# A change to a kernel

A Trainium2 kernel in raw Bass. Each change is traced through the code before it is run; then its result is given, and at the end why.

## The inputs

From the reference program:

~~~python
kernel_name = 'mk_recurrent_d1_jaxref_r8_bffde0'
_drawn_inputs = setup_inputs
def setup_inputs(seed: int=0):
    np.random.seed(seed)
    _w = jnp.asarray
    def _L0_attn_setup():
        import jax, jax.numpy as jnp
        import numpy as np
        from jax.scipy.special import logsumexp
        B, L, E = (2, 128, 128)
        H, D = (8, 64)
        N_ITERS = 20
        key = jax.random.key(seed)
        ks = jax.random.split(key, 5)
        s_in = 1.0 / np.sqrt(E)
        s_out = 1.0 / np.sqrt(H * D)
        return {'x': jax.random.normal(ks[0], (B, L, E), jnp.float32), 'Wq': jax.random.normal(ks[1], (E, H * D), jnp.float32) * s_in, 'bq': jnp.zeros((H * D,), jnp.float32), 'Wk': jax.random.normal(ks[2], (E, H * D), jnp.float32) * s_in, 'bk': jnp.zeros((H * D,), jnp.float32), 'Wv': jax.random.normal(ks[3], (E, H * D), jnp.float32) * s_in, 'bv': jnp.zeros((H * D,), jnp.float32), 'Wo': jax.random.normal(ks[4], (H * D, E), jnp.float32) * s_out, 'bo': jnp.zeros((E,), jnp.float32)}
    _L0_attn_in = _L0_attn_setup()
    def _L0_ffn_setup():
        import jax, jax.numpy as jnp
        import numpy as np
        B, N, D = (4, 256, 128)
        SPARSITY = 0.01
        key = jax.random.key(seed)
        k1, k2, k3 = jax.random.split(key, 3)
        x = jax.random.normal(k1, (B, N, D), dtype=jnp.float32)
        spatial = jax.random.normal(k2, (D, D), dtype=jnp.float32) * 0.02
        freq = jnp.fft.fft(spatial, axis=-1)
        k = int(D * SPARSITY)
        mag = jnp.abs(freq)
        kth = jax.lax.top_k(mag, k)[0][:, -1:]
        w_sparse = jnp.where(mag >= kth, freq, 0.0 + 0j)
        bias = jax.random.normal(k3, (D,), dtype=jnp.float32) * 0.01
        return {'x': x, 'w_freq_real': jnp.real(w_sparse).astype(jnp.float32), 'w_freq_imag': jnp.imag(w_sparse).astype(jnp.float32), 'bias': bias}
    _L0_ffn_in = _L0_ffn_setup()
    _d = {'L0_attn_x': _L0_attn_in['x'], 'L0_attn_Wq': _L0_attn_in['Wq'], 'L0_attn_bq': _L0_attn_in['bq'], 'L0_attn_Wk': _L0_attn_in['Wk'], 'L0_attn_bk': _L0_attn_in['bk'], 'L0_attn_Wv': _L0_attn_in['Wv'], 'L0_attn_bv': _L0_attn_in['bv'], 'L0_attn_Wo': _L0_attn_in['Wo'], 'L0_attn_bo': _L0_attn_in['bo'], 'L0_ffn_w_freq_real': _L0_ffn_in['w_freq_real'], 'L0_ffn_w_freq_imag': _L0_ffn_in['w_freq_imag'], 'L0_ffn_bias': _L0_ffn_in['bias']}
    _x0 = _d['L0_attn_x']
    _d['L0_attn_x'] = jax.random.normal(jax.random.fold_in(jax.random.key(seed), 1), (2, 1024, 128), dtype=_x0.dtype)
    del _x0
    return _d
def setup_inputs(seed=0):
    import zlib
    import numpy as np
    out = dict(_drawn_inputs(seed))
    spreads = {'L0_attn_bq': (0.0, 0.8),
     'L0_attn_bk': (0.0, 0.8),
     'L0_attn_bv': (0.0, 0.342),
     'L0_attn_bo': (0.0, 0.351)}
    factors = {'L0_ffn_bias': 8.0}
    for name, (base, spread) in spreads.items():
        noise = np.random.default_rng([zlib.crc32(name.encode()), seed]).standard_normal(out[name].shape)
        drawn = base * np.exp(spread * noise) if base else spread * noise
        out[name] = jnp.asarray(drawn.astype(out[name].dtype))
    for name, factor in factors.items():
        out[name] = (out[name] * factor).astype(out[name].dtype)
    return out
~~~

## The kernel

This version passes the check below. Parts that the changes do not touch are left out, as marked.

~~~python
from contextlib import ExitStack
import math
import concourse.bass as bass
from concourse import mybir
F32 = mybir.dt.float32
F16 = mybir.dt.float16
BF16 = mybir.dt.bfloat16
ACT = mybir.ActivationFunctionType
ALU = mybir.AluOpType
AX = mybir.AxisListType
P = 128
B, L, E = 2, 1024, 128
H, D = 8, 64
NT = L // P
NM = B * H
ITERS = 20
HALF = ITERS // 2
EPS = 1e-5
SCALE = 1.0 / math.sqrt(D)
SHIFT = 14 * math.log(2.0)
G = 4
GW = P // G
HALF_L = L // 2
# ... lines 24 to 197 stand in the diff
        def sem(name):
            return ctx.enter_context(nc.semaphore(name))
        k_jp = [sb(f"k_jp{s}", [P, NT, 2, L], F16) for s in range(3)]
        k_ip = [sb(f"k_ip{s}", [P, 2, NT, L], F16) for s in range(3)]
        q_main, q_ext = sb("q_main", [P, L], F16), sb("q_ext", [P, L], F16)
        k_main, k_ext = sb("k_main", [P, L], F16), sb("k_ext", [P, L], F16)
# ... lines 204 to 207 left out
        ident = sb("ident", [P, P], F16)
        neg_max = sb("neg_max", [P, NT], F16)
        ps_mv = {r: ctx.enter_context(nc.psum_tensor(f"ps_{r}", [P, 512], F32)) for r in "XY"}
        ps_log = [ctx.enter_context(nc.psum_tensor(f"ps_log{i}", [P, 2, 512], F32)) for i in range(2)]
        ps_row = ctx.enter_context(nc.psum_tensor("ps_row", [P, 2, 512], F32))
        init, ident_zero = sem("init"), sem("ident_zero")
        qk_in, v_in, o_out = sem("qk_in"), sem("v_in"), sem("o_out")
        mv_done = {r: sem(f"mv_done_{r}") for r in "XY"}
        chain = {r: sem(f"chain_{r}") for r in "XY"}
        vec_ready = {r: sem(f"vec_ready_{r}") for r in "XY"}
        log_ready, rows_done = sem("log_ready"), sem("rows_done")
        max_step, neg_ready, bias_ready = sem("max_step"), sem("neg_ready"), sem("bias_ready")
        row_ps, row_ready = sem("row_ps"), sem("row_ready")
        turned = sem("turned")
        exp_done, lo_done = sem("exp_done"), sem("lo_done")
        v0_exp, v0_step, v0_ready = sem("v0_exp"), sem("v0_step"), sem("v0_ready")
# ... lines 224 to 229 stand in the diff
        e_step, e_out, e_written = sem("e_step"), sem("e_out"), sem("e_written")
        block = ctx.enter_context(nc.Block())
        def o_stage(s):
            return k_ip[s][:, 0, 0, :].bitcast(F32)
        def k_stage(s, buf):
# ... lines 235 to 240 stand in the diff
        spare = spare[:, 3 * B * L:]
        e_wo, e_bo = spare[:, 0:H // 2 * E].rearrange("p (c e) -> p c e", e=E), spare[:, H // 2 * E:H // 2 * E + E]
        e_oT = spare[:, H // 2 * E + E:H // 2 * E + E + 2 * 512].rearrange("p (b n) -> p b n", b=2)
        e_id = spare[:, H // 2 * E + E + 2 * 512:H // 2 * E + E + 2 * 512 + P]
# ... lines 245 to 253 left out
        def vec3(s, side):
            return vec[s, side][:, :].rearrange("p (t c) -> p t c", c=3)
# ... lines 256 to 259 left out
        def slot(m_mod):
            return m_mod % 3
        def count(role, R, it, half):
            first = 2 * HALF * (R - 1) if role == "X" else 2 * HALF * R
            return first + 2 * it + half
        def role_slot(role, s):
            return slot(s + 2) if role == "X" else slot(s)
        def wait(eng, semaphore, value):
# ... lines 268 to 274 stand in the diff
                for c in range(3):
                    one_round(t * 3 + (2 + c), (2 + c) % 3, True, True, True, True)
            one_round(14, 14 % 3, True, True, True, True)
# ... lines 278 to 281 left out
        def _(pe):
            def product(role, R, s, it, half):
                n = count(role, R, it, half)
                ms = role_slot(role, s)
                wait(pe, vec_ready[role], n)
                if isinstance(it, int) and it == 0 and half == 0:
                    if role == "X":
# ... lines 289 to 295 stand in the diff
                for pair in range(NT // 2):
                    for h in range(2):
                        for odd in range(2):
                            t = 2 * pair + odd
                            k = k_jp[ms][:, t, h, :] if half == 0 else k_ip[ms][:, h, t, :]
                            for run in range(2):
# ... lines 302 to 304 left out
                                g = GW * (2 * odd + run)
                                last = nc.tensor.matmul(ps_mv[role][g:g + 3, :], w[:, t, :], moving,
                                                        start=(pair == 0 and h == 0), stop=(pair == NT // 2 - 1 and h == 1))
# ... lines 308 to 322 stand in the diff
                    last = nc.tensor.matmul(ps_log[buf][:, f, :], k_ext[0:A_ROW + 1, bass.ts(t, P)], q_ext[0:A_ROW + 1, cols],
                                            start=False, stop=True)
                last.then_inc(log_ready, 1)
            def shifts_as_row(m):
                pe.wait_ge(neg_ready, (NT + 1) * m + 1)
                for t in range(NT):
                    last = nc.tensor.matmul(ps_row[A_ROW:A_ROW + 1, t // 4, (t % 4) * P:(t % 4 + 1) * P], neg_max[:, t:t + 1],
                                            ident[:, :], start=True, stop=True)
                last.then_inc(row_ps, 1)
# ... lines 332 to 356 left out
            def heads_times_wo(u):
# ... lines 358 to 360 left out
                    pe.wait_ge(e_read, c_out - 1)
                for i, (t, c) in enumerate(UNITS[u]):
                    alone = u >= EARLY
# ... lines 364 to 370 stand in the diff
                    for half in range(2):
                        if has_x:
                            product("X", R, s, it, half)
                        after(2 * half)
                        if has_y:
                            product("Y", R, s, it, half)
                        after(2 * half + 1)
# ... lines 378 to 406 left out
            for u in (EARLY, EARLY + 1):
                turn_heads(u)
            for u in (EARLY, EARLY + 1):
# ... lines 410 to 418 stand in the diff
                dve.wait_ge(semaphore, n + 1)
                return nc.vector.tensor_tensor(v[:, :, 2], v[:, :, 1], bf[:, :, 1], ALU.subtract)
            def factor(role, R, s, it, half):
# ... lines 422 to 435 left out
                nc.vector.reduce_sum(v[:, :, 1], tiles[:, 0, :, 0:6], axis=AX.X).then_inc(chain[role], 1)
                dve.wait_ge(chain[role], done + 4)
                nc.vector.reciprocal(v[:, :, 0], v[:, :, 1]).then_inc(chain[role], 1)
                dve.wait_ge(chain[role], done + 5)
                split(ms, side, chain[role], done + 5).then_inc(vec_ready[role], 1)
            def row_max(m, s, t, buf):
# ... lines 442 to 448 stand in the diff
                dve.wait_ge(log_ready, 2 * NT * m + NT + t + 1)
                nc.vector.reduce_max(maxima(s, col), ps_log[buf][:, :, :], axis=AX.XY).then_inc(max_step, 1)
                dve.wait_ge(max_step, NT * m + t + 1)
                nc.vector.tensor_scalar(neg_max[:, col], maxima(s, col), -1.0, None, ALU.mult).then_inc(neg_ready, 1)
                dve.wait_ge(neg_ready, (NT + 1) * m + t + 2)
                nc.vector.tensor_scalar(maxima(s, col), neg_max[:, col], SCALE, SHIFT, ALU.mult, ALU.add).then_inc(bias_ready, 1)
# ... lines 455 to 474 left out
            def one_round(R, s, has_x, has_y, builds, finishes):
                m = R + 1
                def step(it, after=lambda slot_no: None):
                    for half in range(2):
                        if has_x:
                            factor("X", R, s, it, half)
                        after(2 * half)
                        if has_y:
                            factor("Y", R, s, it, half)
                        after(2 * half + 1)
# ... lines 485 to 497 left out
                if builds:
# ... lines 499 to 501 left out
                    dve.wait_ge(v0_exp, m + 1)
                    split(slot(s + 1), "v", v0_step, m).then_inc(v0_ready, 1)
                elif has_y:
                    with dve.Fori(BUILD_IT, HALF) as it:
                        step(it)
                elif has_x:
# ... lines 508 to 513 stand in the diff
        @block.scalar
        def _(act):
            def exponentials(m, s, t, buf):
# ... lines 517 to 534 stand in the diff
                    for c in range(2):
                        act.wait_ge(w_step, 2 * (R - 2) + c + 1)
                        nc.scalar.activation(vals_bf[:, c, :], vals[:, :], ACT.Copy).then_inc(w_copied, 1)
                if not builds:
                    if has_x and not has_y:
# ... lines 540 to 559 stand in the diff
                                    base=0, pattern=[[-1, P]], channel_multiplier=1).then_inc(init, 1)
            def values_and_output(R, ms):
                pool.wait_ge(vec_ready["X"], 2 * HALF * (R - 1))
# ... lines 563 to 575 left out
            def one_round(R, s, has_x, has_y, builds, finishes):
                if isinstance(R, int) and R == NM:
                    pool.wait_ge(av_mm, 4 * STORED)
                    pool.wait_ge(o_out, 16 * STORED)
                    nc.gpsimd.memset(e_id, 0.0).then_inc(e_ident, 1)
                    pool.wait_ge(e_ident, 1)
                    nc.gpsimd.affine_select(out=e_id, in_=e_id, compare_op=ALU.not_equal, fill=1.0,
                                            base=0, pattern=[[-1, P]], channel_multiplier=1).then_inc(e_ident, 1)
                if finishes:
                    values_and_output(R, slot(s + 1))
                if builds:
                    k = k_jp[slot(s + 1)]
                    with pool.Fori(0, NT // 2) as i:
                        for j in range(2):
                            t = i * 2 + j
                            pool.wait_ge(exp_done, 2 * NT * (R + 1) + 2 * t + 2)
# ... lines 592 to 608 stand in the diff
                    sp.dma_start(vals[:, :].unsqueeze(1),
                                 v_dram[bass.ds(R - 1, 1)].rearrange("m p t d -> p m (t d)")).then_inc(v_in, 16)
                if finishes and R - 2 < STORED:
                    sp.wait_ge(o_ready, R - 1)
                    o = o_stage(slot(s + 1))
                    sp.dma_start(o_dram[bass.ds(R - 2, 1)].rearrange("m p t d -> p m (t d)"), o.unsqueeze(1)).then_inc(o_out, 16)
                if R == NM - 1:
                    sp.wait_ge(o_out, 16 * STORED)
# ... lines 617 to 634 stand in the diff
                sp.wait_ge(e_out, c + 1)
# ... lines 636 to 647 stand in the diff
    q_hi, q_lo, k_hi, k_lo = (scratch(n, [NM, D, L], F16) for n in ("q_hi", "q_lo", "k_hi", "k_lo"))
# ... lines 649 to 658 stand in the diff
    import numpy as _np
    import concourse.bacc as _bacc
    from concourse import mybir as _mybir
# ... lines 662 to 664 left out
    turn = 2.0 * _np.pi * (_np.outer(_np.arange(E), _np.arange(E)) % E) / E
# ... lines 666 to 672 left out
~~~

## The check

Each version is built for the chip and then run in the instruction-level simulator with its race detector on. The run must end, and the outputs must be finite and agree with the reference within bounds. A version can fail by a data race, a semaphore race, a deadlock, NaN or inf, wrong values, a read of memory that it has not written, or a refusal by the build. The simulator fills memory that was never written with NaN and refuses most reads of bytes that still belong to an earlier tile.

## Change 1, to the kernel above

~~~diff
--- before.py
+++ after.py
@@ -24,174 +24,7 @@
 A_ROW = D
 def high_halves(ap):
     return ap.bitcast(BF16)[:, 1::2]
-def prologue(nc, x, wq, bq, wk, bk, wv, bv, w_re, w_im, f_bias, dft_cos, dft_sin, q_hi, q_lo, k_hi, k_lo, v_dram, g_dram):
-    T = B * NT
-    with ExitStack() as ctx:
-        def sb(name, shape, dt=F32):
-            return ctx.enter_context(nc.sbuf_tensor(name, shape, dt))
-        def sem(name):
-            return ctx.enter_context(nc.semaphore(name))
-        x_sb = sb("p_x", [P, T, E])
-        sq = sb("p_sq", [P, T, E])
-        xT = sb("p_xT", [P, B * L])
-        wq_sb, wk_sb, wv_sb = sb("p_wq", [P, H * D]), sb("p_wk", [P, H * D]), sb("p_wv", [P, H * D])
-        bq_sb, bk_sb = sb("p_bq", [P, H // 2]), sb("p_bk", [P, H // 2])
-        bv_sb, fb_sb = sb("p_bv", [P, H * D]), sb("p_fb", [P, E])
-        wr, wi = sb("p_wr", [P, P]), sb("p_wi", [P, P])
-        dc, ds_ = sb("p_dc", [P, P]), sb("p_ds", [P, P])
-        neg_ds = sb("p_nds", [P, P])
-        ar, ai = sb("p_ar", [P, P]), sb("p_ai", [P, P])
-        meff = sb("p_meff", [P, P])
-        ident = sb("p_id", [P, P])
-        mean, var, rstd = sb("p_mean", [P, T]), sb("p_var", [P, T]), sb("p_rstd", [P, T])
-        eps = sb("p_eps", [P, 1])
-        hi = {n: sb(f"p_{n}h", [P, H // 2, B * L], F16) for n in "qk"}
-        lo = {n: sb(f"p_{n}l", [P, H // 2, B * L], F16) for n in "qk"}
-        v_sb = sb("p_v", [P, T, H * D])
-        y = sb("p_y", [P, T, E])
-        sig = sb("p_sig", [P, T, E])
-        ps = [ctx.enter_context(nc.psum_tensor(f"p_ps{i}", [P, 512], F32)) for i in range(8)]
-        x_in, w_in, c_in = sem("x_in"), sem("w_in"), sem("c_in")
-        const_ready, ln_step, var_ready, std_ready = sem("const_ready"), sem("ln_step"), sem("var_ready"), sem("std_ready")
-        tr_done, tr_copied = sem("tr_done"), sem("tr_copied")
-        mm_done, hi_done, lo_done = sem("mm_done"), sem("hi_done"), sem("lo_done")
-        f_done, f_copied = sem("f_done"), sem("f_copied")
-        v_mm, v_done, y_mm, y_done, sig_done, g_done = (sem(n) for n in ("v_mm", "v_done", "y_mm", "y_done", "sig_done", "g_done"))
-        written = sem("written")
-        block = ctx.enter_context(nc.Block())
-        QK = [(n, pair, c) for pair in range(H // 2) for n in "qk" for c in range(B * L // 512)]
-        N_QK = len(QK)
-        @block.sync
-        def _(sp):
-            sp.dma_start(x_sb[:, :, :], x.rearrange("b (t p) e -> p (b t) e", p=P)).then_inc(x_in, 16)
-            for dst, src in ((dc, dft_cos), (ds_, dft_sin), (wr, w_re), (wi, w_im)):
-                sp.dma_start(dst[:, :], src).then_inc(c_in, 16)
-            for dst, src in ((wq_sb, wq), (wk_sb, wk), (wv_sb, wv)):
-                sp.dma_start(dst[:, :], src).then_inc(w_in, 16)
-            for dst, src in ((bq_sb, bq), (bk_sb, bk)):
-                sp.dma_start(dst[:, :], src.rearrange("(c p) -> p c", p=P), allow_slow_non_contiguous=True).then_inc(w_in, 16)
-            sp.dma_start(bv_sb[:, :], bv.rearrange("(a n) -> a n", a=1).partition_broadcast(P)).then_inc(w_in, 16)
-            sp.dma_start(fb_sb[:, :], f_bias.rearrange("(a n) -> a n", a=1).partition_broadcast(P)).then_inc(w_in, 16)
-            n_out = 0
-            for i, (n, pair, c) in enumerate(QK):
-                if c % 2 == 0:
-                    continue
-                b = c // 2
-                sp.wait_ge(hi_done, i + 1)
-                sp.wait_ge(lo_done, i + 1)
-                m = b * H + 2 * pair
-                for src, dst in ((hi[n], q_hi if n == "q" else k_hi), (lo[n], q_lo if n == "q" else k_lo)):
-                    sp.dma_start(dst[m:m + 2].rearrange("m d t -> (m d) t"), src[:, pair, b * L:(b + 1) * L]).then_inc(written, 16)
-                    n_out += 1
-            for t in range(T):
-                sp.wait_ge(v_done, t + 1)
-                b, tb = t // NT, t % NT
-                sp.dma_start(v_dram[b * H:(b + 1) * H, :, tb, :].rearrange("h p d -> p h d"),
-                             v_sb[:, t, :].rearrange("p (h d) -> p h d", h=H)).then_inc(written, 16)
-                n_out += 1
-            sp.wait_ge(g_done, 1)
-            sp.dma_start(g_dram, y[:, :, :]).then_inc(written, 16)
-            sp.wait_ge(written, 16 * (n_out + 1))
-        @block.gpsimd
-        def _(pool):
-            nc.gpsimd.memset(eps[:, :], EPS).then_inc(const_ready, 1)
-            nc.gpsimd.memset(ident[:, :], 0.0).then_inc(const_ready, 1)
-            pool.wait_ge(const_ready, 2)
-            nc.gpsimd.affine_select(out=ident[:, :], in_=ident[:, :], compare_op=ALU.not_equal, fill=1.0,
-                                    base=0, pattern=[[-1, P]], channel_multiplier=1).then_inc(const_ready, 1)
-            pool.wait_ge(c_in, 64)
-            nc.gpsimd.tensor_scalar(neg_ds[:, :], ds_[:, :], -1.0, None, ALU.mult).then_inc(const_ready, 1)
-        @block.vector
-        def _(dve):
-            n = [0]
-            def step(ins):
-                n[0] += 1
-                ins.then_inc(ln_step, 1)
-                dve.wait_ge(ln_step, n[0])
-            def over(ap):
-                return ap.unsqueeze(2).broadcast_to([P, T, E])
-            dve.wait_ge(x_in, 16)
-            step(nc.vector.reduce_sum(mean[:, :], x_sb[:, :, :], axis=AX.X))
-            step(nc.vector.tensor_scalar(mean[:, :], mean[:, :], 1.0 / E, None, ALU.mult))
-            step(nc.vector.tensor_tensor(x_sb[:, :, :], x_sb[:, :, :], over(mean[:, :]), ALU.subtract))
-            step(nc.vector.tensor_tensor(sq[:, :, :], x_sb[:, :, :], x_sb[:, :, :], ALU.mult))
-            nc.vector.reduce_sum(var[:, :], sq[:, :, :], axis=AX.X).then_inc(var_ready, 1)
-            dve.wait_ge(std_ready, 1)
-            step(nc.vector.reciprocal(rstd[:, :], var[:, :]))
-            step(nc.vector.tensor_tensor(x_sb[:, :, :], x_sb[:, :, :], over(rstd[:, :]), ALU.mult))
-            for c in range(T // 4):
-                dve.wait_ge(tr_done, c + 1)
-                nc.vector.tensor_copy(xT[:, c * 512:(c + 1) * 512], ps[c][:, :]).then_inc(tr_copied, 1)
-            dve.wait_ge(w_in, 16 * 7)
-            for i, (nm, pair, c) in enumerate(QK):
-                dve.wait_ge(hi_done, i + 1)
-                bias = (bq_sb if nm == "q" else bk_sb)[:, pair:pair + 1]
-                nc.vector.scalar_tensor_tensor(lo[nm][:, pair, c * 512:(c + 1) * 512], ps[i % 4][:, :], bias,
-                                               hi[nm][:, pair, c * 512:(c + 1) * 512], ALU.add, ALU.subtract).then_inc(lo_done, 1)
-            for i, dst in enumerate((ar, ai, meff)):
-                dve.wait_ge(f_done, i + 1)
-                nc.vector.tensor_scalar(dst[:, :], ps[4 + i][:, 0:P], 1.0 if i < 2 else 1.0 / E, None, ALU.mult).then_inc(f_copied, 1)
-            for t in range(T):
-                dve.wait_ge(v_mm, t + 1)
-                nc.vector.tensor_tensor(v_sb[:, t, :], ps[t % 4][:, :], bv_sb[:, :], ALU.add).then_inc(v_done, 1)
-            for c in range(T // 4):
-                dve.wait_ge(y_mm, c + 1)
-                nc.vector.tensor_tensor(y[:, 4 * c:4 * c + 4, :], ps[4 + c % 2][:, :].rearrange("p (t e) -> p t e", t=4),
-                                        fb_sb[:, :].unsqueeze(1).broadcast_to([P, 4, E]), ALU.add).then_inc(y_done, 1)
-            dve.wait_ge(sig_done, 1)
-            nc.vector.tensor_tensor(y[:, :, :], y[:, :, :], sig[:, :, :], ALU.mult).then_inc(g_done, 1)
-        @block.scalar
-        def _(act):
-            act.wait_ge(var_ready, 1)
-            act.wait_ge(const_ready, 1)
-            nc.scalar.activation(var[:, :], var[:, :], ACT.Sqrt, bias=eps[:, 0:1], scale=1.0 / E).then_inc(std_ready, 1)
-            act.wait_ge(w_in, 16 * 7)
-            for i, (n, pair, c) in enumerate(QK):
-                act.wait_ge(mm_done, i + 1)
-                bias = (bq_sb if n == "q" else bk_sb)[:, pair:pair + 1]
-                nc.scalar.activation(hi[n][:, pair, c * 512:(c + 1) * 512], ps[i % 4][:, :], ACT.Identity, bias=bias).then_inc(hi_done, 1)
-            act.wait_ge(y_done, T // 4)
-            nc.scalar.activation(sig[:, :, :], y[:, :, :], ACT.Sigmoid).then_inc(sig_done, 1)
-        @block.tensor
-        def _(pe):
-            pe.wait_ge(const_ready, 3)
-            pe.wait_ge(std_ready, 1)
-            pe.wait_ge(ln_step, 6)
-            for c in range(T // 4):
-                for j in range(4):
-                    last = nc.tensor.transpose(ps[c][:, j * P:(j + 1) * P], x_sb[:, 4 * c + j, :], ident[:, :])
-                last.then_inc(tr_done, 1)
-            pe.wait_ge(tr_copied, T // 4)
-            pe.wait_ge(w_in, 16 * 7)
-            for i, (n, pair, c) in enumerate(QK):
-                if i >= 4:
-                    pe.wait_ge(lo_done, i - 3)
-                w = (wq_sb if n == "q" else wk_sb)[:, pair * P:(pair + 1) * P]
-                nc.tensor.matmul(ps[i % 4][:, :], w, xT[:, c * 512:(c + 1) * 512], start=True, stop=True).then_inc(mm_done, 1)
-            pe.wait_ge(c_in, 64)
-            pe.wait_ge(const_ready, 4)
-            nc.tensor.matmul(ps[4][:, 0:P], wr[:, :], dc[:, :], start=True, stop=False)
-            nc.tensor.matmul(ps[4][:, 0:P], wi[:, :], ds_[:, :], start=False, stop=True).then_inc(f_done, 1)
-            nc.tensor.matmul(ps[5][:, 0:P], wi[:, :], dc[:, :], start=True, stop=False)
-            nc.tensor.matmul(ps[5][:, 0:P], wr[:, :], neg_ds[:, :], start=False, stop=True).then_inc(f_done, 1)
-            pe.wait_ge(f_copied, 2)
-            nc.tensor.matmul(ps[6][:, 0:P], ar[:, :], dc[:, :], start=True, stop=False)
-            nc.tensor.matmul(ps[6][:, 0:P], ai[:, :], neg_ds[:, :], start=False, stop=True).then_inc(f_done, 1)
-            for t in range(T):
-                pe.wait_ge(lo_done, N_QK)
-                if t >= 4:
-                    pe.wait_ge(v_done, t - 3)
-                nc.tensor.matmul(ps[t % 4][:, :], xT[:, t * P:(t + 1) * P], wv_sb[:, :], start=True, stop=True).then_inc(v_mm, 1)
-            pe.wait_ge(f_copied, 3)
-            for c in range(T // 4):
-                if c >= 2:
-                    pe.wait_ge(y_done, c - 1)
-                for j in range(4):
-                    t = 4 * c + j
-                    last = nc.tensor.matmul(ps[4 + c % 2][:, j * P:(j + 1) * P], xT[:, t * P:(t + 1) * P], meff[:, :],
-                                            start=True, stop=True)
-                last.then_inc(y_mm, 1)
-def sinkhorn(nc, q_hi, q_lo, k_hi, k_lo, v_dram, o_dram, x, wo, bo, g_dram, out):
+def gated_sinkhorn_attention(nc, a, q_hi, q_lo, k_hi, k_lo, v_dram, o_dram, g_dram, out):
     with ExitStack() as ctx:
         def sb(name, shape, dt=F32):
             return ctx.enter_context(nc.sbuf_tensor(name, shape, dt))
@@ -224,6 +57,11 @@
         w_step, w_copied, w_ready = sem("w_step"), sem("w_copied"), sem("w_ready")
         av_mm, av_sum = sem("av_mm"), sem("av_sum")
         o_ready = sem("o_ready")
+        x_in, c_in, w_in = [sem(f"x_in{b}") for b in range(B)], sem("c_in"), sem("w_in")
+        const_ready, ln_step, var_ready, std_ready = sem("const_ready"), sem("ln_step"), sem("var_ready"), sem("std_ready")
+        w_mm, w_hi, w_out = sem("w_mm"), sem("w_hi"), sem("w_out")
+        stored_first, stored, stored_v = sem("stored_first"), sem("stored"), [sem(f"stored_v{b}") for b in range(B)]
+        sig_done, g_done = sem("sig_done"), sem("g_done")
         e_in, e_ident = sem("e_in"), sem("e_ident")
         e_turned, e_copied = sem("e_turned"), sem("e_copied")
         e_mm, e_read = sem("e_mm"), sem("e_read")
@@ -235,6 +73,41 @@
             width = P // 2
             at = (NT - 2 + buf) * width
             return k_ip[s][:, :, :, :].rearrange("p h t n -> p (h t) n").bitcast(F32)[:, :, at:at + width]
+        def flat(k, dt=F32):
+            names = "p t h n -> p (t h n)"
+            return k[:, :, :, :].rearrange(names).bitcast(dt) if dt != F16 else k[:, :, :, :].rearrange(names)
+        T = B * NT
+        taken = [0]
+        def piece(n):
+            taken[0] += n
+            return flat(k_ip[2])[:, taken[0] - n:taken[0]]
+        i_x = flat(k_jp[0])[:, 0:T * E].rearrange("p (t e) -> p t e", e=E)
+        i_sq = flat(k_jp[0])[:, T * E:2 * T * E].rearrange("p (t e) -> p t e", e=E)
+        i_hl = {n: flat(k, F16).rearrange("p (h c t) -> p h c t", h=2, c=H // 2) for n, k in (("q", k_jp[1]), ("k", k_ip[1]))}
+        i_v = flat(k_jp[2])[:, 0:NT * H * D].rearrange("p (t n) -> p t n", t=NT)
+        i_y = flat(k_jp[2])[:, NT * H * D:NT * H * D + T * E].rearrange("p (t e) -> p t e", e=E)
+        i_sig = flat(k_jp[2])[:, NT * H * D + T * E:NT * H * D + 2 * T * E].rearrange("p (t e) -> p t e", e=E)
+        i_xT = piece(B * L)
+        i_w = {n: piece(H * D) for n in "qkv"}
+        i_b = {"q": piece(H // 2), "k": piece(H // 2), "v": piece(H * D), "gate": piece(E)}
+        w_re, w_im, d_cos, d_sin, neg_sin, a_re, a_im, gate_map, i_id = (piece(P) for _ in range(9))
+        mean, var, rstd = piece(T), piece(T), piece(T)
+        eps = piece(1)
+        def qk(pair, b):
+            return [("qk", n, pair, 2 * b + c) for n in "qk" for c in range(2)]
+        FIRST = [("turn", 0), ("turn", 1)] + qk(0, 0)
+        LATER = [("turn", 2), ("turn", 3)] + [i for pair in range(1, H // 2) for i in qk(pair, 0)] + \
+                [("fourier", 0), ("fourier", 1), ("fourier", 2)] + [("gate", c) for c in range(T // 4)] + \
+                [i for pair in range(H // 2) for i in qk(pair, 1)] + [("v", t) for t in range(T)]
+        ITEMS = FIRST + LATER
+        GATE_DONE = ITEMS.index(("gate", T // 4 - 1))
+        PER_SLOT = -(-len(LATER) // (2 * NT))
+        def items_after(n):
+            first = len(FIRST) + n * PER_SLOT
+            return range(first, min(first + PER_SLOT, len(ITEMS)))
+        def item_bank(i):
+            return ps_mv["XY"[i % 2]]
+        N_STORED = 16 * (2 * (B * H - 2) + 1)
         e_o = k_jp[1][:, :, :, :].rearrange("p t h n -> p (t h n)").bitcast(F32).rearrange("p (t n) -> p t n", t=B * NT)
         spare = k_ip[1][:, :, :, :].rearrange("p h t n -> p (h t n)").bitcast(F32)
         e_x, e_g, e_y = (spare[:, i * B * L:(i + 1) * B * L].rearrange("p (t e) -> p t e", e=E) for i in range(3))
@@ -268,7 +141,6 @@
             if not isinstance(value, int) or value > 0:
                 eng.wait_ge(semaphore, value)
         def rounds(eng, one_round):
-            one_round(-1, 2, False, False, True, False)
             one_round(0, 0, False, True, True, False)
             one_round(1, 1, True, True, True, False)
             with eng.Fori(0, 4) as t:
@@ -289,7 +161,7 @@
                         pe.wait_ge(vec_ready["Y"], 2 * HALF * R)
                     else:
                         pe.wait_ge(v0_ready, R + 1)
-                        pe.wait_ge(lo_done, 2 + NT * (R + 1))
+                        pe.wait_ge(lo_done, NT * (R + 1))
                 if isinstance(it, int) and it == 0 and half == 1 and role == "Y":
                     pe.wait_ge(turned, 16 * NT * (R + 1))
                 w = vec_bf(ms, "v" if half == 0 else "u")
@@ -308,15 +180,15 @@
                 last.then_inc(mv_done[role], 1)
             def row_logits(m, t, buf):
                 pe.wait_ge(qk_in, 96 * (m + 1))
-                pe.wait_ge(lo_done, 2 + NT * m)
-                pe.wait_ge(rows_done, 2 + NT * m + t - 1)
+                wait(pe, lo_done, NT * m)
+                wait(pe, rows_done, NT * m + t - 1)
                 for f in range(2):
                     last = nc.tensor.matmul(ps_log[buf][:, f, :], q_main[0:D, bass.ts(t, P)],
                                             k_main[0:D, f * HALF_L:(f + 1) * HALF_L], start=True, stop=True)
                 last.then_inc(log_ready, 1)
             def column_logits(m, t, buf):
                 pe.wait_ge(row_ready, m + 1)
-                pe.wait_ge(lo_done, 2 + NT * m + t - 1)
+                wait(pe, lo_done, NT * m + t - 1)
                 for f in range(2):
                     cols = slice(f * HALF_L, (f + 1) * HALF_L)
                     nc.tensor.matmul(ps_log[buf][:, f, :], k_main[:, bass.ts(t, P)], q_main[:, cols], start=True, stop=False)
@@ -364,7 +236,52 @@
                     last = nc.tensor.matmul(ps_log[1][:, c_out % 2, (t % 4) * P:(t % 4 + 1) * P], e_oT[:, u % 2, i * P:(i + 1) * P],
                                             e_wo[:, c, :], start=(alone or i == 0), stop=(alone or i == len(UNITS[u]) - 1))
                 last.then_inc(e_mm, 1)
+            def input_item(i):
+                bank, item = item_bank(i), ITEMS[i]
+                if i >= 2:
+                    pe.wait_ge(w_out, i - 1)
+                if item[0] == "turn":
+                    pe.wait_ge(ln_step, LN_STEPS[item[1] // 2])
+                    for j in range(4):
+                        last = nc.tensor.transpose(bank[:, j * P:(j + 1) * P], i_x[:, 4 * item[1] + j, :], i_id)
+                elif item[0] == "qk":
+                    _, n, pair, c = item
+                    if i - 1 == ITEMS.index(("turn", c)) + 0 or i < len(FIRST):
+                        pe.wait_ge(w_out, min(i, ITEMS.index(("turn", c)) + 1))
+                    last = nc.tensor.matmul(bank[:, :], i_w[n][:, pair * P:(pair + 1) * P], i_xT[:, c * 512:(c + 1) * 512], start=True, stop=True)
+                elif item[0] == "fourier":
+                    if item[1] == 2:
+                        pe.wait_ge(w_out, i)
+                    first, second = ((w_re, d_cos), (w_im, d_sin)), ((w_im, d_cos), (w_re, neg_sin))
+                    (l0, r0), (l1, r1) = (first, second, ((a_re, d_cos), (a_im, neg_sin)))[item[1]]
+                    nc.tensor.matmul(bank[:, 0:P], l0, r0, start=True, stop=False)
+                    last = nc.tensor.matmul(bank[:, 0:P], l1, r1, start=False, stop=True)
+                elif item[0] == "gate":
+                    if item[1] == 0:
+                        pe.wait_ge(w_out, i)
+                    for j in range(4):
+                        t = 4 * item[1] + j
+                        last = nc.tensor.matmul(bank[:, j * P:(j + 1) * P], i_xT[:, t * P:(t + 1) * P], gate_map, start=True, stop=True)
+                else:
+                    t = item[1]
+                    last = nc.tensor.matmul(bank[:, :], i_xT[:, t * P:(t + 1) * P], i_w["v"], start=True, stop=True)
+                last.then_inc(w_mm, 1)
+            pe.wait_ge(const_ready, 4)
+            for i in range(len(FIRST)):
+                if i == 2:
+                    pe.wait_ge(w_in, 16 * 7)
+                input_item(i)
+            pe.wait_ge(c_in, 64)
             pe.wait_ge(init, INIT)
+            for t in range(NT):
+                row_logits(0, t, t % 2)
+                for i in items_after(t):
+                    input_item(i)
+            shifts_as_row(0)
+            for t in range(NT):
+                column_logits(0, t, t % 2)
+                for i in items_after(NT + t):
+                    input_item(i)
             def one_round(R, s, has_x, has_y, builds, finishes):
                 m = R + 1
                 def step(it, after=lambda slot_no: None):
@@ -410,9 +327,7 @@
                 heads_times_wo(u)
         @block.vector
         def _(dve):
-            for r in "XY":
-                nc.vector.memset(ps_mv[r][:, :], 0.0).then_inc(rows_done, 1)
-            nc.vector.memset(k_ext[A_ROW:A_ROW + 1, :], 1.0).then_inc(lo_done, 2)
+            nc.vector.memset(k_ext[A_ROW:A_ROW + 1, :], 1.0).then_inc(init, 1)
             def split(s, side, semaphore, n):
                 v, bf = vec3(s, side), vec_bf(s, side)
                 nc.vector.tensor_tensor(v[:, :, 1], v[:, :, 0], bf[:, :, 0], ALU.subtract).then_inc(semaphore, 1)
@@ -442,7 +357,7 @@
                 dve.wait_ge(log_ready, 2 * NT * m + t + 1)
                 nc.vector.reduce_max(maxima(s, bass.ds(t, 1)), ps_log[buf][:, :, :], axis=AX.XY).then_inc(rows_done, 1)
             def negate_rows(m, s):
-                dve.wait_ge(rows_done, 2 + NT * m + NT)
+                dve.wait_ge(rows_done, NT * m + NT)
                 nc.vector.tensor_scalar(neg_max[:, :], maxima(s, slice(None)), -1.0, None, ALU.mult).then_inc(neg_ready, 1)
             def column_max(m, s, t, buf):
                 col = bass.ts(t, 1)
@@ -508,6 +423,69 @@
                     for it in range(BUILD_IT, HALF):
                         step(it, lambda n: output_group((it - BUILD_IT) // 2 - 1) if n == 0 and it > BUILD_IT and it % 2 == 0 else None)
                     output_group(3)
+            steps = [0]
+            def then(ins):
+                steps[0] += 1
+                ins.then_inc(ln_step, 1)
+                dve.wait_ge(ln_step, steps[0])
+            def over_tokens(ap, b):
+                return ap[:, b * NT:(b + 1) * NT].unsqueeze(2).broadcast_to([P, NT, E])
+            def variances(b):
+                part = slice(b * NT, (b + 1) * NT)
+                then(nc.vector.reduce_sum(mean[:, part], i_x[:, part, :], axis=AX.X))
+                then(nc.vector.tensor_scalar(mean[:, part], mean[:, part], 1.0 / E, None, ALU.mult))
+                then(nc.vector.tensor_tensor(i_x[:, part, :], i_x[:, part, :], over_tokens(mean, b), ALU.subtract))
+                then(nc.vector.tensor_tensor(i_sq[:, part, :], i_x[:, part, :], i_x[:, part, :], ALU.mult))
+                nc.vector.reduce_sum(var[:, part], i_sq[:, part, :], axis=AX.X).then_inc(var_ready, 1)
+            def normalise(b):
+                part = slice(b * NT, (b + 1) * NT)
+                dve.wait_ge(std_ready, b + 1)
+                then(nc.vector.reciprocal(rstd[:, part], var[:, part]))
+                then(nc.vector.tensor_tensor(i_x[:, part, :], i_x[:, part, :], over_tokens(rstd, b), ALU.mult))
+            def input_item(i):
+                bank, item = item_bank(i), ITEMS[i]
+                dve.wait_ge(w_mm, i + 1)
+                if item[0] == "turn":
+                    ins = nc.vector.tensor_copy(i_xT[:, item[1] * 512:(item[1] + 1) * 512], bank[:, :])
+                elif item[0] == "qk":
+                    _, n, pair, c = item
+                    part = i_hl[n][:, :, pair, c * 512:(c + 1) * 512]
+                    dve.wait_ge(w_hi, sum(it[0] == "qk" for it in ITEMS[:i + 1]))
+                    ins = nc.vector.scalar_tensor_tensor(part[:, 1], bank[:, :], i_b[n][:, pair:pair + 1], part[:, 0], ALU.add, ALU.subtract)
+                elif item[0] == "fourier":
+                    ins = nc.vector.tensor_scalar((a_re, a_im, gate_map)[item[1]], bank[:, 0:P], (1.0, 1.0, 1.0 / E)[item[1]], None, ALU.mult)
+                elif item[0] == "gate":
+                    ins = nc.vector.tensor_tensor(i_y[:, 4 * item[1]:4 * item[1] + 4, :], bank[:, :].rearrange("p (t e) -> p t e", t=4),
+                                                  i_b["gate"].unsqueeze(1).broadcast_to([P, 4, E]), ALU.add)
+                else:
+                    t = item[1]
+                    if t == NT:
+                        dve.wait_ge(stored_v[0], 16 * NT)
+                    ins = nc.vector.tensor_tensor(i_v[:, t % NT, :], bank[:, :], i_b["v"], ALU.add)
+                ins.then_inc(w_out, 1)
+            dve.wait_ge(x_in[0], 16)
+            variances(0)
+            normalise(0)
+            dve.wait_ge(x_in[1], 16)
+            variances(1)
+            dve.wait_ge(w_in, 16 * 7)
+            for i in range(len(FIRST)):
+                input_item(i)
+            normalise(1)
+            assert steps[0] == LN_STEPS[1]
+            for t in range(NT):
+                row_max(0, 2, t, t % 2)
+                for i in items_after(t):
+                    input_item(i)
+            negate_rows(0, 2)
+            for t in range(NT):
+                column_max(0, 2, t, t % 2)
+                for i in items_after(NT + t):
+                    input_item(i)
+            dve.wait_ge(v0_exp, 1)
+            split(slot(2 + 1), "v", v0_step, 0).then_inc(v0_ready, 1)
+            dve.wait_ge(sig_done, 1)
+            nc.vector.tensor_tensor(i_y, i_y, i_sig, ALU.mult).then_inc(g_done, 1)
             rounds(dve, one_round)
             output_group(4)
             output_group(5)
@@ -517,18 +495,48 @@
                 k = k_jp[slot(s + 1)]
                 logits = ps_log[buf][:, :, :].rearrange("p f n -> p (f n)")
                 bias = maxima(s, bass.ds(t, 1))
-                act.wait_ge(lo_done, 2 + NT * m + t - 1)
+                wait(act, lo_done, NT * m + t - 1)
                 act.wait_ge(bias_ready, NT * m + t + 1)
                 nc.scalar.activation(k[:, bass.ds(t, 1), 0, :], logits.unsqueeze(1), ACT.Exp, bias=bias, scale=SCALE).then_inc(exp_done, 1)
                 nc.scalar.activation(k_stage(slot(s + 1), buf), logits.rearrange("p (b n) -> p b n", b=2 * NT), ACT.Exp, bias=bias,
                                      scale=SCALE).then_inc(exp_done, 1)
+            def row_to_operand(m):
+                act.wait_ge(row_ps, m + 1)
+                nc.scalar.activation(q_ext[A_ROW:A_ROW + 1, :], ps_row[A_ROW:A_ROW + 1, :, :].rearrange("p f n -> p (f n)"), ACT.Copy)\
+                    .then_inc(row_ready, 1)
+            def starting_v(m, s):
+                nc.scalar.activation(vec3(slot(s + 1), "v")[:, :, 0], neg_max[:, :], ACT.Exp, scale=-SCALE).then_inc(v0_exp, 1)
             def copy_unit(u):
                 act.wait_ge(e_turned, u + 1)
                 if u >= 2:
                     act.wait_ge(e_mm, u - 1)
                 width = len(UNITS[u]) * P
                 nc.scalar.activation(e_oT[:, u % 2, 0:width], ps_log[0][:, u % 2, 0:width], ACT.Copy).then_inc(e_copied, 1)
-            act.wait_ge(init, INIT)
+            def input_item(i):
+                if ITEMS[i][0] == "qk":
+                    _, n, pair, c = ITEMS[i]
+                    act.wait_ge(w_mm, i + 1)
+                    nc.scalar.activation(i_hl[n][:, 0, pair, c * 512:(c + 1) * 512], item_bank(i)[:, :], ACT.Identity,
+                                         bias=i_b[n][:, pair:pair + 1]).then_inc(w_hi, 1)
+            act.wait_ge(const_ready, 1)
+            for b in range(B):
+                part = slice(b * NT, (b + 1) * NT)
+                act.wait_ge(var_ready, b + 1)
+                nc.scalar.activation(var[:, part], var[:, part], ACT.Sqrt, bias=eps, scale=1.0 / E).then_inc(std_ready, 1)
+            act.wait_ge(w_in, 16 * 7)
+            for i in range(len(FIRST)):
+                input_item(i)
+            for t in range(NT):
+                for i in items_after(t):
+                    input_item(i)
+            row_to_operand(0)
+            for t in range(NT):
+                exponentials(0, 2, t, t % 2)
+                for i in items_after(NT + t):
+                    input_item(i)
+            starting_v(0, 2)
+            act.wait_ge(w_out, GATE_DONE + 1)
+            nc.scalar.activation(i_sig, i_y, ACT.Sigmoid).then_inc(sig_done, 1)
             def one_round(R, s, has_x, has_y, builds, finishes):
                 m = R + 1
                 if finishes:
@@ -540,20 +548,27 @@
                         for u in range(EARLY):
                             copy_unit(u)
                     return
-                act.wait_ge(row_ps, m + 1)
-                nc.scalar.activation(q_ext[A_ROW:A_ROW + 1, :], ps_row[A_ROW:A_ROW + 1, :, :].rearrange("p f n -> p (f n)"), ACT.Copy)\
-                    .then_inc(row_ready, 1)
+                row_to_operand(m)
+                if isinstance(R, int) and R == 0:
+                    act.wait_ge(stored, N_STORED)
                 wait(act, av_mm, 4 * (m - 2) if not isinstance(m, int) or m >= 3 else 0)
                 wait(act, o_out, 16 * (m - 2) if not isinstance(m, int) or m >= 3 else 0)
                 with act.Fori(0, NT // 2) as i:
                     for j in range(2):
                         exponentials(m, s, i * 2 + j, j)
-                nc.scalar.activation(vec3(slot(s + 1), "v")[:, :, 0], neg_max[:, :], ACT.Exp, scale=-SCALE).then_inc(v0_exp, 1)
+                starting_v(m, s)
             rounds(act, one_round)
             copy_unit(EARLY)
             copy_unit(EARLY + 1)
         @block.gpsimd
         def _(pool):
+            nc.gpsimd.memset(eps, EPS).then_inc(const_ready, 1)
+            nc.gpsimd.memset(i_id, 0.0).then_inc(const_ready, 1)
+            pool.wait_ge(const_ready, 2)
+            nc.gpsimd.affine_select(out=i_id, in_=i_id, compare_op=ALU.not_equal, fill=1.0,
+                                    base=0, pattern=[[-1, P]], channel_multiplier=1).then_inc(const_ready, 1)
+            pool.wait_ge(c_in, 64)
+            nc.gpsimd.tensor_scalar(neg_sin, d_sin, -1.0, None, ALU.mult).then_inc(const_ready, 1)
             nc.gpsimd.memset(ident[:, :], 0.0).then_inc(ident_zero, 1)
             pool.wait_ge(ident_zero, 1)
             nc.gpsimd.affine_select(out=ident[:, :], in_=ident[:, :], compare_op=ALU.not_equal, fill=1.0,
@@ -592,17 +607,70 @@
                             pieces = "p o (b n) -> p (o b) n"
                             nc.gpsimd.tensor_tensor(k[:, bass.ds(t, 1), 1, :].rearrange(pieces, b=2 * NT), k_stage(slot(s + 1), j),
                                                     k[:, bass.ds(t, 1), 0, :].rearrange(pieces, b=2 * NT), ALU.subtract).then_inc(lo_done, 1)
+            one_round(-1, 2, False, False, True, False)
             rounds(pool, one_round)
         @block.sync
         def _(sp):
-            sp.wait_ge(init, INIT)
+            def load_qk(m):
+                if m == 0:
+                    sp.wait_ge(stored_first, 16 * 4)
+                for dst, src in ((q_main[0:D, :], q_hi), (q_main[D:P, :], q_lo), (q_ext[0:D, :], q_hi),
+                                 (k_main[0:D, :], k_hi), (k_main[D:P, :], k_hi), (k_ext[0:D, :], k_lo)):
+                    sp.dma_start(dst, src[m]).then_inc(qk_in, 16)
+            def turn_tile(m, ms, t):
+                sp.wait_ge(lo_done, NT * m + t + 1)
+                sp.dma_start_transpose(k_ip[ms][:, :, :, t * P:(t + 1) * P].rearrange("p h t n -> p (h t) n"),
+                                       k_jp[ms][:, t, :, :].rearrange("p h n -> p (h n)")).then_inc(turned, 16)
+            tokens = a["L0_attn_x"].rearrange("b (t p) e -> b p t e", p=P)
+            for b in range(B):
+                sp.dma_start(i_x[:, b * NT:(b + 1) * NT, :], tokens[b]).then_inc(x_in[b], 16)
+            for n in "qkv":
+                sp.dma_start(i_w[n], a[f"L0_attn_W{n}"]).then_inc(w_in, 16)
+            for n in "qk":
+                sp.dma_start(i_b[n], a[f"L0_attn_b{n}"].rearrange("(c p) -> p c", p=P), allow_slow_non_contiguous=True).then_inc(w_in, 16)
+            for dst, src in ((i_b["v"], a["L0_attn_bv"]), (i_b["gate"], a["L0_ffn_bias"])):
+                sp.dma_start(dst, src.rearrange("(a n) -> a n", a=1).partition_broadcast(P)).then_inc(w_in, 16)
+            for dst, src in ((d_cos, "dft_cos"), (d_sin, "dft_sin"), (w_re, "L0_ffn_w_freq_real"), (w_im, "L0_ffn_w_freq_imag")):
+                sp.dma_start(dst, a[src]).then_inc(c_in, 16)
+            n_stored = [0]
+            def store_item(i):
+                item = ITEMS[i]
+                if item[0] == "qk" and item[3] % 2:
+                    _, n, pair, c = item
+                    b = c // 2
+                    m = b * H + 2 * pair
+                    sp.wait_ge(w_out, i + 1)
+                    for h, dst in enumerate({"q": (q_hi, q_lo), "k": (k_hi, k_lo)}[n]):
+                        sp.dma_start(dst[m:m + 2].rearrange("m d t -> (m d) t"), i_hl[n][:, h, pair, b * L:(b + 1) * L])\
+                            .then_inc(stored_first if m == 0 else stored, 16)
+                        n_stored[0] += m > 0
+                if item[0] == "v":
+                    b, t = item[1] // NT, item[1] % NT
+                    sp.wait_ge(w_out, i + 1)
+                    sp.dma_start(v_dram[b * H:(b + 1) * H, :, t, :].rearrange("h p d -> p h d"),
+                                 i_v[:, t, :].rearrange("p (h d) -> p h d", h=H)).then_inc(stored_v[b], 16)
+            for i in range(len(FIRST)):
+                store_item(i)
+            load_qk(0)
+            for t in range(NT):
+                for i in items_after(t):
+                    store_item(i)
+            for t in range(NT):
+                for i in items_after(NT + t):
+                    store_item(i)
+                turn_tile(0, 0, t)
+            sp.wait_ge(g_done, 1)
+            sp.dma_start(g_dram, i_y).then_inc(stored, 16)
+            assert 16 * (n_stored[0] + 1) == N_STORED
             def one_round(R, s, has_x, has_y, builds, finishes):
                 m = R + 1
                 if builds:
-                    wait(sp, log_ready, 2 * NT * m)
-                    for dst, src in ((q_main[0:D, :], q_hi), (q_main[D:P, :], q_lo), (q_ext[0:D, :], q_hi),
-                                     (k_main[0:D, :], k_hi), (k_main[D:P, :], k_hi), (k_ext[0:D, :], k_lo)):
-                        sp.dma_start(dst.unsqueeze(1), src[bass.ds(m, 1)].rearrange("m d t -> d m t")).then_inc(qk_in, 16)
+                    sp.wait_ge(log_ready, 2 * NT * m)
+                    if R == 1:
+                        sp.wait_ge(stored, N_STORED)
+                        for b in range(B):
+                            sp.wait_ge(stored_v[b], 16 * NT)
+                    load_qk(m)
                 if finishes:
                     sp.wait_ge(av_mm, 4 * (R - 1))
                 if has_x:
@@ -617,18 +685,16 @@
                     for i in range(STORED):
                         b, h = i // H, i % H
                         sp.dma_start(e_o[:, b * NT:(b + 1) * NT, h * D:(h + 1) * D], o_dram[i]).then_inc(e_in, 16)
-                    sp.dma_start(e_wo, wo.rearrange("(c p) e -> p c e", p=P)).then_inc(e_in, 16)
-                    sp.dma_start(e_bo, bo.rearrange("(a n) -> a n", a=1).partition_broadcast(P)).then_inc(e_in, 16)
-                    sp.dma_start(e_x, x.rearrange("b (t p) e -> p (b t) e", p=P)).then_inc(e_in, 16)
+                    sp.dma_start(e_wo, a["L0_attn_Wo"].rearrange("(c p) e -> p c e", p=P)).then_inc(e_in, 16)
+                    sp.dma_start(e_bo, a["L0_attn_bo"].rearrange("(a n) -> a n", a=1).partition_broadcast(P)).then_inc(e_in, 16)
+                    sp.dma_start(e_x, a["L0_attn_x"].rearrange("b (t p) e -> p (b t) e", p=P)).then_inc(e_in, 16)
                     sp.dma_start(e_g, g_dram).then_inc(e_in, 16)
                 if builds:
                     if finishes:
                         sp.wait_ge(o_out, 16 * (R - 1))
                     for t in range(NT):
-                        sp.wait_ge(lo_done, 2 + NT * m + t + 1)
-                        sp.dma_start_transpose(k_ip[slot(s + 1)][:, :, :, t * P:(t + 1) * P].rearrange("p h t n -> p (h t) n"),
-                                               k_jp[slot(s + 1)][:, t, :, :].rearrange("p h n -> p (h n)")).then_inc(turned, 16)
-            for R in range(-1, NM + 2):
+                        turn_tile(m, slot(s + 1), t)
+            for R in range(0, NM + 2):
                 one_round(R, R % 3, 1 <= R <= NM, 0 <= R < NM, R + 1 < NM, R >= 2)
             out_tiles = out.rearrange("b (t p) e -> p (b t) e", p=P)
             for c in range(4):
@@ -636,12 +702,13 @@
                 sp.dma_start(out_tiles[:, 4 * c:4 * c + 4, :], e_y[:, 4 * c:4 * c + 4, :]).then_inc(e_written, 16)
             sp.wait_ge(e_written, 16 * 4)
 CHAIN = 6
+LN_STEPS = (6, 12)
 VALUES_AT = (1, 2, 3, 4)
 ROWS_AT = (2, 3, 4, 5)
 SHIFT_AT = 6
 BUILD_IT = HALF - NT
 STORED = NM - 2
-INIT = 1
+INIT = 2
 def build(nc, a, out):
     def scratch(name, shape, dt):
         return nc.dram_tensor(name, shape, dt, kind="Internal").ap()
@@ -649,10 +716,7 @@
     v_dram = scratch("v_scratch", [NM, P, NT, D], F32)
     o_dram = scratch("o_scratch", [STORED, P, NT, D], F32)
     g_dram = scratch("g_scratch", [P, B * NT, E], F32)
-    prologue(nc, a["L0_attn_x"], a["L0_attn_Wq"], a["L0_attn_bq"], a["L0_attn_Wk"], a["L0_attn_bk"], a["L0_attn_Wv"], a["L0_attn_bv"],
-             a["L0_ffn_w_freq_real"], a["L0_ffn_w_freq_imag"], a["L0_ffn_bias"], a["dft_cos"], a["dft_sin"],
-             q_hi, q_lo, k_hi, k_lo, v_dram, g_dram)
-    sinkhorn(nc, q_hi, q_lo, k_hi, k_lo, v_dram, o_dram, a["L0_attn_x"], a["L0_attn_Wo"], a["L0_attn_bo"], g_dram, out)
+    gated_sinkhorn_attention(nc, a, q_hi, q_lo, k_hi, k_lo, v_dram, o_dram, g_dram, out)
 _INS = ["L0_attn_x", "L0_attn_Wq", "L0_attn_bq", "L0_attn_Wk", "L0_attn_bk", "L0_attn_Wv", "L0_attn_bv", "L0_attn_Wo", "L0_attn_bo",
         "L0_ffn_w_freq_real", "L0_ffn_w_freq_imag", "L0_ffn_bias"]
 def kernel(**inputs):
~~~

### Trace

1. Hunks in order.
- `prologue` is removed with its block, buffers and eight PSUM banks; `sinkhorn` is renamed.
- New semaphores: `x_in[b]`, `c_in`, `w_in`, `const_ready`, `ln_step`, `var_ready`, `std_ready`, `w_mm`, `w_hi`, `w_out`, `stored_first`, `stored`, `stored_v[b]`, `sig_done`, `g_done`.
- Aliases: `i_x`, `i_sq` in `k_jp[0]`; `i_hl["q"]` is `k_jp[1]`, `i_hl["k"]` is `k_ip[1]`; `i_v`, `i_y`, `i_sig` in `k_jp[2]`; `piece` cuts `k_ip[2]`; `item_bank` alternates `ps_mv["X"]`, `ps_mv["Y"]`.
- `rounds` loses round -1.
- PE waits on `lo_done` and `rows_done` lose the offset 2.
- PE gains `input_item` and an unrolled build of head 0.
- DVE loses both `ps_mv` memsets; the `k_ext` memset now increments `init`.
- `negate_rows` loses the offset; DVE gains layer norm, items, gate.
- ACT loses `wait_ge(init, INIT)`, gains items, sigmoid, a wait on `stored` at R = 0.
- Pool gains constants and its own round -1.
- SP gains loads, `store_item`, `load_qk`, `turn_tile`; its loop starts at R = 0.
- `LN_STEPS`, `INIT = 2`, `build`.

2. Space and item counts. Each `k_*` holds 8192 fp32 per partition. `k_jp[2]`: 4096 + 2048 + 2048 = 8192, exact. Pieces: 2048 + 1536 + 648 + 1152 + 48 + 1 = 5433, inside. `FIRST` has 6 items, `LATER` 2 + 12 + 3 + 4 + 16 + 16 = 53, `PER_SLOT` = 4. Indices: turns 6, 7; qk batch 0 at 8 to 19; fourier 20 to 22; gate 23 to 26; qk batch 1 at 27 to 42; v 43 to 58. Slots 0 to 7 cover 6 to 37, slots 8 to 13 cover 38 to 58. Stores on `stored`: 7 pairs × 2 names × 2 halves = 28, plus `g_dram` = 29; `N_STORED` = 16 × (28 + 1) agrees, so the assert holds.

3. Item banks. PE item i waits `w_out >= i - 1`, meaning DVE has finished item i - 2, the last user of that bank. DVE's qk read waits `w_hi`, so ACT and DVE never share the bank at once. Item 2 waits `w_out >= 1` for `i_xT` chunk 0, item 3 waits 2 for chunk 1. Gate 23 waits 23, covering `gate_map` and turns 6, 7. Closed by those waits.

4. Does head 0 overwrite `i_x`, `i_sq` too early? `exponentials(0, 2, ...)` writes `k_jp[0]` after `row_to_operand(0)`, which follows `row_ps`, raised by PE after turn 7 and after `ln_step >= 12`. Ordered. `k_stage(0, buf)` uses columns 384 to 511 of `k_ip[0]`, tiles 6 and 7; `turn_tile` t = 6 waits `lo_done >= 7`, after Pool's read of buffer 0, and t = 7 waits 8.

5. Removed memsets of `ps_mv`. The waits that went with them were only the offsets. Products write partitions g to g + 2 only. Every other partition was written by items; the last two, v 57 (Y) and 58 (X), fill `bank[:, :]` with finite numbers instead of zeros. DVE's reads in `factor` are left out; the printed `tiles[:, 0, :, 0:6]` does not show which partitions reach the sum. Wrong values are possible, and not established. The first Y product waits `v0_ready >= 1`, after DVE's item 58. The first X product waits `vec_ready["Y"] >= 20`.

6. Counts after the offsets. `rows_done` gets 8 per head; `row_logits(0, t)` waits t - 1, skipped at t = 0, 1. `lo_done` gets 8 per head; `turn_tile(0, 0, 7)` waits 8. `init` gets DVE 1 plus Pool 1, and PE waits for 2. ACT's lost `init` wait is replaced by `log_ready` chains from PE.

7. Deadlock in the unrolled build? DVE item 51 waits `stored_v[0] >= 128`, needing SP's stores of items 43 to 50. SP stores 50 in its trip t = 3, after `turn_tile(0, 0, 2)`, which needs `lo_done >= 3`, hence `column_max` t = 2, which DVE did before item 46. PE item 53 waits `w_out >= 52`, reachable. No cycle.

8. Loads for head 1. SP's R = 0 has `builds` true and m = 1:
`sp.wait_ge(log_ready, 2 * NT * m)` (16), then `if R == 1: sp.wait_ge(stored, ...)` is skipped, then `load_qk(1)`. Head 1 was stored with head 0: `dst[m:m + 2]` at m = 0 on `stored_first`, and SP waited for 64 in `load_qk(0)`. Ordered. At R = 1, m = 2, the waits on `stored` and `stored_v` precede `load_qk(2)` and the first `v_dram` load. Closed.

9. `k_jp[1]`, `k_ip[1]` at R = 0. ACT waits `stored >= N_STORED` before the exponentials of head 1 write slot 1. The `stored_first` stores also read `i_hl`; they precede `qk_in`, hence `log_ready`. SP's `turn_tile(1, 1, t)` waits `lo_done`, which follows those exponentials. Closed.

10. Slot 2 at R = 1, m = 2. ACT writes `k_jp[2]` over `i_v`, `i_y`, `i_sig`. The `g_dram` read is covered by `stored`. The `i_v` stores: SP waits `stored_v` before `load_qk(2)`, then `qk_in` to PE, `log_ready`, `bias_ready` to ACT. `k_ip[2]` pieces were last read by items before `v0_ready`. Ordered. `finishes` starts at R = 2 with `o_stage(0)`, untouched by the aliases.

11. Gate. The sigmoid waits `w_out >= 27`; the product waits `sig_done`, and DVE's in-place write follows ACT's read. Fine.

12. Same-engine neighbours. `variances(1)` follows `then`; `normalise(1)` waits `std_ready >= 2`. PE's turn 0 waits `ln_step >= 6`, while DVE writes only batch 1. DVE's write of `i_v` for item 51 onward follows the wait at t = NT. Pool's `const_ready`: ACT waits 1, met first by the `eps` memset, while the `i_id` memset follows without a wait; both increments come from one queue. The Trainium skill, GPSIMD Engine Reference, says an instruction completes when all eight cores are done, and each core runs its share in sequence, so count 1 implies `eps` is written.

13. Shared DMA semaphores. Waits on `w_in` (112), `c_in` (64), `stored_first` (64), `stored`, `stored_v` are all full totals. `qk_in`: PE waits 96 before head 1's loads, which follow `log_ready >= 16`. `turned`: head 1's transposes follow `lo_done >= 9`; PE's wait for 128 comes at Y's first half 1 in R = 0, and head 1's exponentials need PE's later build, whose lines are partly left out. `split(0, "v", v0_step, 0)` matches m = 0.

14. `load_qk` now passes `src[m]` with an integer m, a [D, L] region onto [64, L]. Shapes agree. PSUM stays at 2 + 4 + 2 banks.

15. Weighing. No certain fault was found. The riskiest new access is ACT's write over `i_v` in `k_jp[2]`, closed by `sp.wait_ge(stored_v[b], 16 * NT)` through `qk_in`. The open risk is the non-zero residue in `ps_mv`, which depends on omitted lines. The forecast is a pass.

Verdict before the run: it passes the check (chance of passing: 62 in 100).

### Result

The version passed the check.

## Why change 1 passed

A near version failed with a semaphore race:

~~~text
SemaphoreRace: DVE (I-6228) waits for semaphore $130 x_in >= 16, which can be met by SP (I-10884) (incremented it to 16) and also by SP (I-10885) (incremented it to 32): on hardware the wait may pass after either.
~~~

From that version to this one:

~~~diff
--- before.py
+++ after.py
@@ -58,8 +58,8 @@
         av_mm, av_sum = sem("av_mm"), sem("av_sum")
         o_ready = sem("o_ready")
-        x_in, c_in, w_in = sem("x_in"), sem("c_in"), sem("w_in")
+        x_in, c_in, w_in = [sem(f"x_in{b}") for b in range(B)], sem("c_in"), sem("w_in")
         const_ready, ln_step, var_ready, std_ready = sem("const_ready"), sem("ln_step"), sem("var_ready"), sem("std_ready")
         w_mm, w_hi, w_out = sem("w_mm"), sem("w_hi"), sem("w_out")
-        stored_first, stored, stored_v = sem("stored_first"), sem("stored"), sem("stored_v")
+        stored_first, stored, stored_v = sem("stored_first"), sem("stored"), [sem(f"stored_v{b}") for b in range(B)]
         sig_done, g_done = sem("sig_done"), sem("g_done")
         e_in, e_ident = sem("e_in"), sem("e_ident")
@@ -461,11 +461,11 @@
                     t = item[1]
                     if t == NT:
-                        dve.wait_ge(stored_v, 16 * NT)
+                        dve.wait_ge(stored_v[0], 16 * NT)
                     ins = nc.vector.tensor_tensor(i_v[:, t % NT, :], bank[:, :], i_b["v"], ALU.add)
                 ins.then_inc(w_out, 1)
-            dve.wait_ge(x_in, 16)
+            dve.wait_ge(x_in[0], 16)
             variances(0)
             normalise(0)
-            dve.wait_ge(x_in, 32)
+            dve.wait_ge(x_in[1], 16)
             variances(1)
             dve.wait_ge(w_in, 16 * 7)
@@ -624,5 +624,5 @@
             tokens = a["L0_attn_x"].rearrange("b (t p) e -> b p t e", p=P)
             for b in range(B):
-                sp.dma_start(i_x[:, b * NT:(b + 1) * NT, :], tokens[b]).then_inc(x_in, 16)
+                sp.dma_start(i_x[:, b * NT:(b + 1) * NT, :], tokens[b]).then_inc(x_in[b], 16)
             for n in "qkv":
                 sp.dma_start(i_w[n], a[f"L0_attn_W{n}"]).then_inc(w_in, 16)
@@ -649,5 +649,5 @@
                     sp.wait_ge(w_out, i + 1)
                     sp.dma_start(v_dram[b * H:(b + 1) * H, :, t, :].rearrange("h p d -> p h d"),
-                                 i_v[:, t, :].rearrange("p (h d) -> p h d", h=H)).then_inc(stored_v, 16)
+                                 i_v[:, t, :].rearrange("p (h d) -> p h d", h=H)).then_inc(stored_v[b], 16)
             for i in range(len(FIRST)):
                 store_item(i)
@@ -669,5 +669,6 @@
                     if R == 1:
                         sp.wait_ge(stored, N_STORED)
-                        sp.wait_ge(stored_v, 16 * T)
+                        for b in range(B):
+                            sp.wait_ge(stored_v[b], 16 * NT)
                     load_qk(m)
                 if finishes:
~~~

The change splits the load of `x`. The removed prologue had one DMA into `x_sb`, so `wait_ge(x_in, 16)` was its full count. Now SP issues two loads with no wait between them, and DVE starts `variances(0)` after the first. The lines that keep this right are `[sem(f"x_in{b}") for b in range(B)]`, `.then_inc(x_in[b], 16)` and the waits `x_in[0], 16` and `x_in[1], 16`: each semaphore has one DMA, so 16 means that batch has landed.

The near version put both loads on one `x_in` and waited for 16, then 32. The message names DVE I-6228 waiting for `x_in >= 16`, met by I-10884 or I-10885, the loads of batch 0 and batch 1, the only two DMAs that increment `x_in`. The rule comes from the Trainium skill, DMA: Bandwidth & Descriptors: each DMA engine posts its own increment, so with two DMAs in flight on one semaphore the later one can fill the earlier one's count. DVE could then normalise tokens that have not arrived. The wait for 32 was a full total and sound.

The same hunks split `stored_v`, which the message does not name. By the code, batch 1's stores wait for `w_out`, raised after DVE's wait at `t == NT`; the shared form alone is not run. The simulator pass settles nothing about the chip.

The trace in hindsight. Step 13 applied the deciding rule, a full total of the DMAs that can be in flight on a semaphore, to `w_in`, `c_in`, `stored_first`, `stored` and `stored_v`, but left out `x_in[b]`, which appears only in step 1; that is the line the near version broke. Steps 3, 7 and 10 closed the bank reuse, the `stored_v[0]` cycle and the overwrite of `k_jp[2]`. Step 5 rested on the left-out reads in `factor`, and step 13 on left-out lines for `turned`. The result settles both for the check: with the memsets of `ps_mv` gone the values stay within bounds, and no semaphore race is reported on `turned`.

To carry over. When a change splits one DMA into several that are in flight together and a consumer waits for only the first, check that each has its own semaphore, or that every increment which a wait on the shared one does not count is ordered after that wait or after the increments that it counts.
